# A change to a kernel

A Trainium2 kernel in raw Bass. Each change is traced through the code before it is run; then its result is given, and at the end why.

## The inputs

From the reference program:

~~~python
kernel_name = 'mk_vit_tower_cls_d2_tok_img768_r4_31c7b2'
~~~

The reference program's inputs, by name, type and shape:

~~~text
x: float32 [32, 3, 128, 128]
cls_tok: float32 [1, 1, 192]
L0_tok_a1_n1g: float32 [147]
L0_tok_a1_n1b: float32 [147]
L0_tok_a1_kqvw: float32 [147, 192]
L0_tok_a1_kqvb: float32 [192]
L0_tok_a1_projw: float32 [64, 64]
L0_tok_a1_projb: float32 [64]
L0_tok_a1_n2g: float32 [64]
L0_tok_a1_n2b: float32 [64]
L0_tok_a1_w1: float32 [64, 64]
L0_tok_a1_b1: float32 [64]
L0_tok_a1_w2: float32 [64, 64]
L0_tok_a1_b2: float32 [64]
L0_tok_a1_w: float32 [32, 64]
L0_tok_a2_n1g: float32 [576]
L0_tok_a2_n1b: float32 [576]
L0_tok_a2_kqvw: float32 [576, 192]
L0_tok_a2_kqvb: float32 [192]
L0_tok_a2_projw: float32 [64, 64]
L0_tok_a2_projb: float32 [64]
L0_tok_a2_n2g: float32 [64]
L0_tok_a2_n2b: float32 [64]
L0_tok_a2_w1: float32 [64, 64]
L0_tok_a2_b1: float32 [64]
L0_tok_a2_w2: float32 [64, 64]
L0_tok_a2_b2: float32 [64]
L0_tok_a2_w: float32 [32, 64]
L0_tok_proj_w: float32 [576, 192]
L0_tok_proj_b: float32 [192]
L0_attn_QW_w: float32 [192, 192]
L0_attn_QW_b: float32 [192]
L0_attn_KW_w: float32 [192, 192]
L0_attn_KW_b: float32 [192]
L0_attn_VW_w: float32 [192, 192]
L0_attn_VW_b: float32 [192]
L0_attn_OW_w: float32 [192, 192]
L0_attn_OW_b: float32 [192]
L0_ffn_ln1_g: float32 [192]
L0_ffn_ln1_b: float32 [192]
L0_ffn_qkv_w: float32 [576, 192]
L0_ffn_proj_w: float32 [192, 192]
L0_ffn_proj_b: float32 [192]
L0_ffn_ln2_g: float32 [192]
L0_ffn_ln2_b: float32 [192]
L0_ffn_gate_w: float32 [8, 192]
L0_ffn_gate_b: float32 [8]
L0_ffn_w1: float32 [8, 768, 192]
L0_ffn_b1: float32 [8, 768]
L0_ffn_w2: float32 [8, 192, 768]
L0_ffn_b2: float32 [8, 192]
L1_attn_A_w1: float32 [192, 384]
L1_attn_A_b1: float32 [384]
L1_attn_A_w2: float32 [384, 16]
L1_attn_A_b2: float32 [16]
L1_attn_B_w1: float32 [192, 384]
L1_attn_B_b1: float32 [384]
L1_attn_B_w2: float32 [384, 16]
L1_attn_B_b2: float32 [16]
L1_attn_C_w1: float32 [192, 384]
L1_attn_C_b1: float32 [384]
L1_attn_C_w2: float32 [384, 16]
L1_attn_C_b2: float32 [16]
L1_attn_d_w1: float32 [192, 192]
L1_attn_d_b1: float32 [192]
L1_attn_d_w2: float32 [192, 192]
L1_attn_d_b2: float32 [192]
L1_attn_D_param: float32 [192]
L1_attn_log_dt: float32 [192]
L1_ffn_Wg: float32 [8, 192]
L1_ffn_bg: float32 [8]
L1_ffn_W1: float32 [8, 469, 192]
L1_ffn_W2: float32 [8, 469, 192]
L1_ffn_W3: float32 [8, 192, 469]
~~~

## The kernel

This version passes the check below. Parts that the changes do not touch are left out, as marked.

~~~python
from contextlib import ExitStack
import concourse.bass as bass
from concourse import mybir
from concourse.alu_op_type import AluOpType as ALU
ACT = mybir.ActivationFunctionType
F32 = mybir.dt.float32
I32, U32 = mybir.dt.int32, mybir.dt.uint32
AX_X = mybir.AxisListType.X
PARTS = 128
BANK = 512
IMAGES, CHANNELS, SIDE = 32, 3, 128
EMB, FEATS = 64, 32
# ... lines 13 to 15 left out
def spread(ap, axis, n):
    shape = list(ap.shape)
    return ap.unsqueeze(axis).broadcast_to(shape[:axis] + [n] + shape[axis:])
def wait(eng, sem, n):
    if not isinstance(n, int) or n > 0:
        eng.wait_ge(sem, n)
class Stage:
    def __init__(self, nc, ctx, name):
        self.nc, self.ctx, self.name = nc, ctx, name
    def sbuf(self, name, shape, dtype=F32):
        return self.ctx.enter_context(self.nc.sbuf_tensor(f"{self.name}_{name}", shape, dtype))
    def psum(self):
        return self.ctx.enter_context(self.nc.psum_tensor(f"{self.name}_psum", [PARTS, 8 * BANK], F32))
    def sem(self, name):
        return self.nc.alloc_semaphore(name=f"{self.name}_{name}")
# ... lines 31 to 35 left out
class Later:
    KT = [(0, 128), (128, 128), (256, 128), (384, 128), (512, 65)]
    TAPS, DIM_IN = 9, 576
    def __init__(self, nc, ctx, src, w, pw, pb):
        self.nc, self.src, self.w, self.pw, self.pb = nc, src, w, pw, pb
        st = Stage(nc, ctx, "a2w")
# ... lines 42 to 48 left out
        self.mask = st.sbuf("mask", [PARTS, 4])
# ... lines 50 to 58 left out
        self.s_clear, self.s_w, self.s_raw, self.s_brow, self.s_gain, self.s_turn, self.s_wt, self.s_feat = (
            st.sem(n) for n in ("clear", "w", "raw", "brow", "gain", "turn", "wt", "feat"))
        self.s_x = [st.sem(f"x{p}") for p in range(2)]
# ... lines 62 to 172 left out
def patches(nc, name, image, rows_c, dst, w, later):
    quads, tiles, steps = 2, 8, IMAGES
    KERN, MAIN, REM, SLOT = 147, 126, 21, 32
# ... lines 176 to 181 left out
    with ExitStack() as ctx:
        st = Stage(nc, ctx, name)
        ps = st.psum()
# ... lines 185 to 194 left out
        X = [st.sbuf(f"X{p}", [PARTS, 21, 35]) for p in range(2)]
# ... lines 196 to 201 left out
        mask = st.sbuf("mask", [PARTS, 4])
# ... lines 203 to 207 left out
        s = {n: st.sem(n) for n in names}
# ... lines 209 to 231 left out
        def scale(pool, i, p):
# ... lines 233 to 236 left out
            nc.gpsimd.tensor_tensor(R[:, :, 1:1 + REM].rearrange("p t (a b) -> p t a b", b=7), windows(p, 18, 3),
                                    spread(spread(rstd[:], 2, 3), 3, 7), ALU.mult).then_inc(s["tail"], 1)
            wait(pool, s["tm0"], i)
            wait(pool, s["tm1"], i)
            nc.gpsimd.tensor_tensor(H[:].rearrange("p t (a b) -> p t a b", b=7), windows(p, 0, 18),
                                    spread(spread(rstd[:], 2, 18), 3, 7), ALU.mult).then_inc(s["norm"], 1)
        def copy(eng, i, p):
            eng.dma_start(dram(rows_c, i * IMG + 2 * LINE, [(SIDE, CHANNELS), (LINE, SIDE), (1, SIDE)]),
                          dram(image, i * (CHANNELS * SIDE * SIDE), [(SIDE * SIDE, CHANNELS), (SIDE, SIDE), (1, SIDE)])).then_inc(s["copied%d" % p], 16)
# ... lines 246 to 253 left out
        with ExitStack() as ctx2:
            s2 = Stage(nc, ctx2, name + "_prep")
            s_w, s_v, s_id, s_small, s_clear, s_mask, s_raw, s_gain, s_mean, s_wide, s_kq, s_kqs, s_feat, s_wb, s_b1, s_row, s_gb, s_pad = (
                s2.sem(n) for n in ("w", "v", "id", "small", "clear", "mask", "raw", "gain", "mean", "wide", "kq", "kqs", "feat", "wb", "b1", "row", "gb", "pad"))
# ... lines 258 to 306 left out
            def _(act):
                copy(act, 0, 0)
                act.wait_ge(s["edge"], 1)
                for end in (0, SIDE + 2):
                    act.dma_start(dram(rows_c, end * LINE, [(IMG, IMAGES), (1, 2 * LINE)]), zeros[:]).then_inc(s_pad, 16)
# ... lines 312 to 317 left out
            def _(pool):
# ... lines 319 to 334 left out
                nc.gpsimd.memset(mask[:], 1.0).then_inc(s["ones"], 1)
# ... lines 336 to 344 left out
            def _(dve):
# ... lines 346 to 365 left out
                nc.vector.tensor_copy(gbp[:, MAIN:].rearrange("p (r s) -> p r s", s=SLOT)[:, :, 1:1 + REM].rearrange("p r (c x) -> p r c x", c=CHANNELS),
                                      spread(taken[:, 6], 1, 4)).then_inc(s_wide, 1)
# ... lines 368 to 374 left out
                nc.vector.tensor_scalar(W[0:MAIN, 0:3 * EMB], W[0:MAIN, 0:3 * EMB], gbm[0:MAIN, 0:1], None, ALU.mult).then_inc(s_gain, 1)
# ... lines 376 to 382 left out
                nc.vector.tensor_tensor(W[0:MAIN, 0:3 * EMB], W[0:MAIN, 0:3 * EMB], ps[0:MAIN, BANK:BANK + 3 * EMB], ALU.add).then_inc(s_gain, 1)
# ... lines 384 to 399 left out
            def _(pe):
                pe.wait_ge(s_id, 2)
                pe.wait_ge(s_wide, 4)
                nc.tensor.transpose(ps[0:MAIN, 2 * BANK + FEATS:2 * BANK + FEATS + 2], gbp[:, 0:MAIN], ident[0:2, 0:2]).then_inc(s_kq, 1)
                nc.tensor.transpose(ps[:, 2 * BANK + FEATS + 2:2 * BANK + FEATS + 4], gbp[:, MAIN:], ident[0:2, 0:2]).then_inc(s_kq, 1)
# ... lines 405 to 414 left out
                nc.tensor.matmul(main, Call[0:SLOT, 0:MAIN], Wrem[0:SLOT, 0:3 * EMB], start=False, stop=True).then_inc(s_mean, 1)
# ... lines 416 to 418 left out
                nc.tensor.transpose(ps[:, 3 * BANK:3 * BANK + MAIN], W[0:MAIN, 0:2 * EMB], ident[0:MAIN, 0:MAIN]).then_inc(s_kq, 1)
# ... lines 420 to 475 left out
        def _(sp):
            pic = 33 * 33 * EMB
            def border():
                sp.wait_ge(s["zero"], 1)
                sp.dma_start(dram(dst, 0, [(pic, IMAGES), (1, 33 * EMB)]), BDz[:]).then_inc(s["border"], 16)
# ... lines 481 to 509 left out
        def _(pool):
            def body(t, p):
# ... lines 512 to 514 left out
                if live(l):
# ... lines 516 to 519 left out
                    nc.gpsimd.tensor_tensor(yb[:], y[:], spread(b2[:], 1, tiles), ALU.add).then_inc(s["yb"], 1)
# ... lines 521 to 524 left out
        def _(dve):
# ... lines 526 to 528 left out
            nc.vector.tensor_copy(same[:], spread(one[:], 1, 4)).then_inc(s["same"], 1)
            def exponent(i, q):
# ... lines 531 to 536 left out
                nc.vector.tensor_tensor(z[:, :, tl, :].rearrange("p a t f -> p t a f"), KQ[q][:, :, 3 * EMB:COLS].rearrange("p t (a f) -> p t a f", a=2),
                                        spread(xd[:, tl, :], 3, FEATS), ALU.subtract).then_inc(s["z%d" % q], 1)
            def keep_kp(i):
                dve.wait_ge(s["kp"], i + 1)
                wait(dve, s["num"], 2 * i)
                nc.vector.tensor_tensor(BD[:], spread(KP, 1, 4), spread(mask[:], 2, EMB + 1), ALU.mult).then_inc(s["kps"], 1)
            def attend(i, p):
# ... lines 544 to 551 left out
                for b in range(2):
                    nc.vector.tensor_tensor(y[:, 4 * b:4 * b + 4, :], NUM[b][:, :, 0:EMB], spread(rden[:, b, :], 2, EMB), ALU.mult).then_inc(s["ymul"], 1)
# ... lines 554 to 564 left out
            def normalise2(i):
                dve.wait_ge(s["rstd2"], i + 1)
                wait(dve, s["yt"], i)
                nc.vector.tensor_tensor(yn[:], y[:], spread(rstd2[:], 2, EMB), ALU.mult).then_inc(s["norm2"], 1)
# ... lines 569 to 596 left out
        def _(act):
# ... lines 598 to 610 left out
            def body(t, p):
# ... lines 612 to 637 left out
                if live(t):
                    for q in range(quads):
                        act.wait_ge(s["tm%d" % q], t + 1)
                        wait(act, s["kq%d" % q], t)
                        nc.scalar.copy(hT[0:MAIN, q, :], ps[0:MAIN, q * BANK:(q + 1) * BANK]).then_inc(s["th%d" % q], 1)
# ... lines 643 to 652 left out
        def _(pe):
# ... lines 654 to 662 left out
            def turn_main(i, q):
# ... lines 664 to 668 left out
                for j in range(4):
                    last = nc.tensor.transpose(ps[0:MAIN, q * BANK + PARTS * j:q * BANK + PARTS * j + PARTS], H[:, 4 * q + j, :], ident[:])
# ... lines 671 to 676 left out
            def add_mains(i, tiles_):
                for q, j in tiles_:
                    last = nc.tensor.matmul(KQ[q][:, j, :], hT[0:MAIN, q, PARTS * j:PARTS * j + PARTS], W[0:MAIN, :], start=False, stop=True)
# ... lines 680 to 778 left out
DIM, SEQ, HALF = 192, 65, 96
TOKENS = IMAGES * SEQ
TILE, NTILE = 104, 20
def tokens(nc, later, dst, h0, cls, rows, known, ahead):
    tiles, steps, width = 4, IMAGES // 2, 577
# ... lines 784 to 789 left out
    with ExitStack() as ctx:
        st = Stage(nc, ctx, "a2")
        ps = st.psum()
        ident, W, PW, projw1, w1, w2, b1, b2 = later.ident, later.W, later.PW, later.projw1, later.w1, later.w2, later.b1, later.b2
        projb, mask, mhalf, epst, X = later.projb, later.mask, later.mhalf, later.epst, later.X
# ... lines 795 to 821 left out
        s = {n: st.sem(n) for n in names}
# ... lines 823 to 836 left out
        def _(sp):
# ... lines 838 to 866 left out
            sp.dma_start(dram(dst, 0, [(PIC, IMAGES), (1, 17 * EMB)]), later.BDz[0:IMAGES, 0:17 * EMB]).then_inc(s["border"], 16)
            sp.dma_start(dram(dst, 17 * EMB, [(PIC, IMAGES), (17 * EMB, 16), (1, EMB)]),
                         later.BDz[0:IMAGES, 0:16 * EMB].rearrange("p (a b) -> p a b", b=EMB)).then_inc(s["border"], 16)
            sp.dma_start(dram(h0, 0, [(SEQ * DIM, IMAGES), (1, DIM)]), dram(cls, 0, [(0, IMAGES), (1, DIM)])).then_inc(s["cls"], 16)
# ... lines 871 to 885 left out
        def _(pool):
# ... lines 887 to 905 left out
            def bias_v(i):
                pool.wait_ge(s["v"], i + 1)
                wait(pool, s["y"], i)
                nc.gpsimd.tensor_tensor(vp[:], v1[:, :, 0:EMB], spread(projb[:], 1, tiles), ALU.add).then_inc(s["vp"], 1)
            def bias_y(i):
                pool.wait_ge(s["y"], i + 1)
                wait(pool, s["fin"], i)
                nc.gpsimd.tensor_tensor(yb[:], y[:], spread(b2[:], 1, tiles), ALU.add).then_inc(s["yb"], 1)
# ... lines 914 to 922 left out
        def _(dve):
# ... lines 924 to 947 left out
            def exponent(i):
# ... lines 949 to 953 left out
                nc.vector.tensor_tensor(z[:].rearrange("p a t f -> p t a f"), KQ[:, :, 3 * EMB:COLS].rearrange("p t (a f) -> p t a f", a=2),
                                        spread(xd[:], 3, FEATS), ALU.subtract).then_inc(s["z"], 1)
            def keep_kp(i):
                dve.wait_ge(s["kp"], i + 1)
                wait(dve, s["num"], i)
                nc.vector.tensor_tensor(BD[:], spread(KP, 1, 4), spread(mask[:], 2, EMB + 1), ALU.mult).then_inc(s["bd"], 1)
            def attend(i):
# ... lines 961 to 967 left out
                nc.vector.tensor_tensor(y[:], NUM[:, :, 0:EMB], spread(rden[:], 2, EMB), ALU.mult).then_inc(s["ymul"], 1)
# ... lines 969 to 1035 left out
        def _(act):
# ... lines 1037 to 1057 left out
            def keep_kv(i):
                act.wait_ge(s["kv"], i + 1)
                wait(act, s["kp"], i)
                nc.scalar.copy(kvT[:].rearrange("p (i r) f -> p i r f", i=2), spread(KV.rearrange("p (i f) -> p i f", f=FEATS), 2, 2)).then_inc(s["kvs"], 1)
# ... lines 1062 to 1269 left out
HEADS = 12
class AttentionWeights:
    def __init__(self, nc, ctx, name, w, second):
        st = Stage(nc, ctx, name)
# ... lines 1274 to 1278 left out
        self.s_w = st.sem("w")
# ... lines 1280 to 1302 left out
def attention(nc, name, raw, rows, known, stats, w, wts, second, fetch=None, ahead=None):
    HG = 6
    with ExitStack() as ctx:
        st = Stage(nc, ctx, name)
        ident = st.sbuf("ident", [PARTS, PARTS])
        WO = st.sbuf("WO", [HALF + 1, 2, DIM])
        mask = st.sbuf("mask", [HALF, HG])
        qT = st.sbuf("qT", [HALF, 2, TOKENS])
        kT = st.sbuf("kT", [HALF, 2, TOKENS])
        own = st.sbuf("own", [HALF, 2])
# ... lines 1313 to 1318 stand in the diff
            xT = s2.sbuf("xT", [PARTS, 2, TOKENS])
            xn = s2.sbuf("xn", [TILE, NTILE, DIM])
            norm = NormedColumns(nc, s2, ps, None, rows, xT, ident, xn, raw=raw, known=known, halves=False)
            W = s2.sbuf("W", [PARTS, 2, 3 * PARTS + DIM])
            raw, bq, lnb, g = wts.raw, wts.bq, wts.lnb, wts.g
            rawo = s2.sbuf("rawo", [HALF, 2, DIM])
            vb = s2.sbuf("vb", [SEQ, DIM]) if second else wts.vb
            lnbs = s2.sbuf("lnbs", [PARTS, 2, SEQ]) if second else None
# ... lines 1327 to 1332 stand in the diff
            def made(b):
                if b < 2:
                    return ps[:, (WB + b) * BANK:(WB + b) * BANK + COLS]
                return ps[:, (WB + 2) * BANK:(WB + 4) * BANK].rearrange("p (h c) -> p h c", h=2)[:, :, 0:PART]
            def kept(to, b):
# ... lines 1338 to 1345 left out
            def _(pool):
                norm.constants(pool)
                nc.gpsimd.memset(mask[:], 1.0).then_inc(s_mask, 1)
                pool.wait_ge(s_mask, 1)
                nc.gpsimd.affine_select(out=mask[:], in_=mask[:], compare_op=ALU.is_ge, fill=0.0, base=0,
                                        pattern=[[-16, HG]], channel_multiplier=1).then_inc(s_mask, 1)
                pool.wait_ge(s_mask, 2)
                nc.gpsimd.affine_select(out=mask[:], in_=mask[:], compare_op=ALU.is_ge, fill=0.0, base=15,
                                        pattern=[[16, HG]], channel_multiplier=-1).then_inc(s_mask, 1)
# ... lines 1355 to 1358 left out
                for c in range(NCH):
                    pool.wait_ge(s_e, 3 * (c + 1))
                    pool.wait_ge(s_f, 3 * (c + 1))
                    at = slice(COLS * c, COLS * c + COLS)
                    for e in range(2):
                        nc.gpsimd.tensor_scalar(kown[:, :, e, at], kT[:, :, at], own[:, e:e + 1], None, ALU.mult)
            @block.tensor
            def _(pe):
# ... lines 1367 to 1393 left out
                def queries_and_keys(chunk):
# ... lines 1395 to 1397 left out
                    wait(pe, s_e, 3 * c)
# ... lines 1399 to 1415 left out
                for n in range(IMAGES // GROUP):
                    if n == 1:
                        pe.wait_ge(s_e, 3 * NCH)
                        pe.wait_ge(s_f, 3 * NCH)
                    wait(pe, s_vs, 4 * (n - 1))
                    for kb in (1, 0):
                        for i in range(GROUP):
                            k, h, x = i // 4, i % 2, (i % 4) // 2
                            bank = 4 * (n % 2) + 2 * k + h
                            rows_ = slice(EMB * h, EMB * h + EMB) if kb else slice(0, PARTS)
                            at = SEQ * (GROUP * n + i)
                            last = nc.tensor.matmul(ps[0:SEQ, bank * BANK + DIM * x:bank * BANK + DIM * x + DIM], xT[rows_, kb, at:at + SEQ],
# ... lines 1428 to 1433 stand in the diff
                if second:
                    nc.scalar.copy(lnbs[:, 0, :], lnb[:, 0:1].broadcast_to([PARTS, SEQ])).then_inc(s_c, 1)
                    nc.scalar.copy(lnbs[0:EMB, 1, :], lnb[0:EMB, 1:2].broadcast_to([EMB, SEQ])).then_inc(s_c, 1)
                act.wait_ge(s_t, 1)
                turned = ps[:, WB * BANK:(WB + 2) * BANK].rearrange("p (b k c) -> p b k c", k=2, c=PARTS)
# ... lines 1439 to 1453 left out
                    nc.scalar.copy(bq[:], ps[:, 0:3]).then_inc(s_g, 1)
                    nc.scalar.copy(vb[:], ps[0:SEQ, 3 * BANK:3 * BANK + DIM]).then_inc(s_g, 1)
                def last_keys(c):
                    for b in range(3):
                        act.wait_ge(s_qk, 3 * c + b + 1)
# ... lines 1459 to 1464 stand in the diff
                    dve.wait_ge(s_mask, 3)
                    for e in range(2):
                        nc.vector.reduce_sum(own[:, e:e + 1], mask[:, e::2], axis=AX_X).then_inc(s_own, 1)
                norm.normalise(dve, owners)
                wts.arrived(dve)
                if second:
                    dve.wait_ge(s_g, 4)
                for c in range(NCH):
                    for b, to in enumerate((qT[:, 0], qT[:, 1], kT[:, 0])):
                        dve.wait_ge(s_qk, 3 * c + b + 1)
# ... lines 1475 to 1480 stand in the diff
                        bank = 2 * (n % 4) + h
                        nc.vector.tensor_tensor(v[:, 4 * n + h:4 * n + 4:2, :], ps[0:SEQ, bank * BANK:bank * BANK + 2 * DIM].rearrange("p (x c) -> p x c", x=2),
                                                spread(vb[:], 1, 2), ALU.add).then_inc(s_vs, 1)
        with ExitStack() as ctx2:
            s2 = Stage(nc, ctx2, name + "_images")
            ps = s2.psum()
            PAIRS, MAIN, SLOTS = IMAGES // 2, SEQ - 1, HEADS
            LATE = IMAGES * SLOTS // PARTS
            mx = s2.sbuf("mx", [PARTS, SLOTS])
            sums = s2.sbuf("sums", [PARTS, SLOTS])
            rs = [s2.sbuf(f"rs{p}", [PARTS, SLOTS]) for p in range(2)]
            S = [s2.sbuf(f"S{p}", [PARTS, SLOTS, SEQ]) for p in range(2)]
            E = [s2.sbuf(f"E{p}", [PARTS, SLOTS, SEQ]) for p in range(2)]
# ... lines 1494 to 1506 stand in the diff
            bL = ps[0:SEQ, 6 * BANK:6 * BANK + IMAGES * SLOTS]
            bR = ps[:, 7 * BANK:7 * BANK + LATE * SEQ].rearrange("p (b k) -> p b k", k=SEQ)
            block = ctx2.enter_context(nc.Block())
            if ahead:
                @block.sync
# ... lines 1512 to 1514 left out
            def _(pool):
                for t in range(PAIRS + 3):
                    n, m = t - 2, t - 3
                    if 0 <= m < PAIRS:
                        pool.wait_ge(s["lT"], 1)
                        wait(pool, s["av"], m - 1)
                        nc.gpsimd.tensor_copy(pT[m % 2][:, :, :, MAIN], lateP[:, 2 * m * SLOTS:2 * (m + 1) * SLOTS].rearrange("p (n s) -> p s n", n=2)).then_inc(s["late"], 1)
                    if 0 <= n < PAIRS:
                        pool.wait_ge(s["rs"], n + 1)
                        wait(pool, s["pt"], 3 * (n - 1))
# ... lines 1525 to 1532 stand in the diff
                        dve.wait_ge(s["exp"], n + 1)
                        wait(dve, s["rs"], n)
                        nc.vector.reduce_sum(sums[:], E[n % 2][:], axis=AX_X).then_inc(s["sum"], 1)
                        dve.wait_ge(s["sum"], n + 1)
                        wait(dve, s["p"], n - 1)
# ... lines 1538 to 1543 left out
                    if t < PAIRS:
# ... lines 1545 to 1548 left out
                        nc.vector.tensor_tensor(S[t % 2][:].rearrange("p (j x) k -> p j x k", j=3), bS,
                                                spread(mx[:].rearrange("p (j x) -> p j x", j=3), 3, SEQ), ALU.subtract).then_inc(s["sub"], 1)
                    if t == 1:
                        dve.wait_ge(s["lrow"], 1)
                        nc.vector.reduce_max(lmx[:], bR, axis=AX_X).then_inc(s["lmx"], 1)
                        dve.wait_ge(s["lmx"], 1)
                        nc.vector.tensor_tensor(lS[:], bR, spread(lmx[:], 2, SEQ), ALU.subtract).then_inc(s["lsub"], 1)
                    if t == 2:
                        dve.wait_ge(s["lexp"], 1)
                        nc.vector.reduce_sum(lsum[:], lE[:], axis=AX_X).then_inc(s["lsum"], 1)
                        dve.wait_ge(s["lsum"], 1)
                        nc.vector.reciprocal(lrs[:], lsum[:]).then_inc(s["lrs"], 1)
                        dve.wait_ge(s["lrs"], 1)
                        nc.vector.tensor_tensor(lE[:], lE[:], spread(lrs[:], 2, SEQ), ALU.mult).then_inc(s["lp"], 1)
            @block.scalar
            def _(act):
                for t in range(PAIRS + 4):
                    n, m = t - 3, t - 4
                    if 0 <= n < PAIRS:
                        wait(act, s["av"], n - 1)
                        for b in range(3):
                            act.wait_ge(s["pt"], 3 * n + b + 1)
                            nc.scalar.copy(pT[n % 2][:, 4 * b:4 * b + 4, :, 0:MAIN],
                                           ps[0:SEQ, (3 + b) * BANK:(4 + b) * BANK].rearrange("p (s n q) -> p s n q", n=2, q=MAIN)).then_inc(s["pts"], 1)
                    if 0 <= m < PAIRS:
                        act.wait_ge(s["av"], m + 1)
                        wait(act, s["sel"], m)
                        nc.scalar.activation(odd[:], bA[:, :, :, 1, :], ACT.Copy, scale=own[:, 1:2]).then_inc(s["odd"], 1)
                    if t < PAIRS:
                        act.wait_ge(s["sub"], t + 1)
# ... lines 1579 to 1587 stand in the diff
                    if t == 2:
                        act.wait_ge(s["lback"], 1)
                        nc.scalar.copy(lateP[:], bL).then_inc(s["lT"], 1)
            @block.tensor
            def _(pe):
                for t in range(PAIRS + 4):
                    n, m = t - 3, t - 4
                    if t < PAIRS:
                        wait(pe, s["sub"], t)
                        for g in range(2):
                            for i in range(2):
                                at = SEQ * (2 * t + i)
                                for j in range(3):
                                    c = j * BANK + 2 * SEQ * g
                                    last = nc.tensor.matmul(ps[MAIN * i:MAIN * i + MAIN, c:c + 2 * SEQ].rearrange("p (e k) -> p e k", e=2),
# ... lines 1603 to 1617 stand in the diff
                    if t == 2:
                        pe.wait_ge(s["lp"], 1)
                        for b in range(LATE):
                            last = nc.tensor.transpose(bL[:, PARTS * b:PARTS * b + PARTS], lE[:, b, :], ident[:])
                        last.then_inc(s["lback"], 1)
# ... lines 1623 to 1639 left out
        with ExitStack() as ctx2:
            s2 = Stage(nc, ctx2, name + "_last")
            ps = s2.psum()
            s_pr, s_res = s2.sem("pr"), s2.sem("res")
# ... lines 1644 to 1663 left out
class NormedColumns:
# ... lines 1665 to 1668 left out
    def __init__(self, nc, st, ps, src, rows, xT, ident, xn, affine=None, raw=None, known=None, halves=True):
        self.nc, self.ps, self.src, self.rows, self.xT, self.ident, self.xn = nc, ps, src, rows, xT, ident, xn
# ... lines 1671 to 1678 left out
        self.loaded, self.gains, self.ident_done, self.consts, self.stat, self.moment, self.root, self.normed, self.in_psum, self.turned = (
            st.sem("norm_" + n) for n in ("loaded", "gains", "ident", "consts", "stat", "moment", "root", "normed", "in_psum", "turned"))
# ... lines 1681 to 1702 left out
    def normalise(self, dve, meanwhile=None):
# ... lines 1704 to 1719 left out
        for n, (a, b) in enumerate(self.PIECES):
            dve.wait_ge(self.root, n + 1)
            for i in range(a, b):
                nc.vector.tensor_scalar(self.xn[:, i, :], frm[:, i, :], tmp[:, 0, i:i + 1], self.rstd[:, i:i + 1], ALU.subtract, ALU.mult).then_inc(self.normed, 1)
# ... lines 1724 to 1727 left out
    def turn(self, pe, then=None):
        for n in range(self.COPIES):
            g, kb = n // 2, n % 2
            wait(pe, self.turned, n - self.BANKS + 1)
            for j in range(self.PER):
# ... lines 1733 to 1735 left out
                if self.halves:
                    last = self.nc.tensor.transpose(self.ps[0:HALF, c:c + TILE], self.xn[:, tile, HALF * kb:HALF * kb + HALF], self.ident[0:TILE, 0:TILE])
                elif kb == 0:
                    last = self.nc.tensor.transpose(self.ps[:, c:c + TILE], self.xn[:, tile, 0:PARTS], self.ident[0:TILE, 0:TILE])
                else:
                    last = self.nc.tensor.transpose(self.ps[0:EMB, c:c + TILE], self.xn[:, tile, PARTS:DIM], self.ident[0:TILE, 0:TILE])
# ... lines 1742 to 1746 left out
    def copy(self, act, then=None):
        if self.affine:
            act.wait_ge(self.gains, 64)
        for n in range(self.COPIES):
            g, kb = n // 2, n % 2
            act.wait_ge(self.in_psum, n + 1)
            rows = HALF if self.halves else EMB if kb else PARTS
            out = self.xT[0:rows, kb, self.PER * TILE * g:self.PER * TILE * (g + 1)]
            got = self.ps[0:rows, (1 + n % self.BANKS) * BANK:(1 + n % self.BANKS) * BANK + self.PER * TILE]
            if self.affine:
                self.nc.scalar.activation(out, got, ACT.Identity, scale=self.gb[:, 0, kb:kb + 1], bias=self.gb[:, 1, kb:kb + 1]).then_inc(self.turned, 1)
            else:
                last = self.nc.scalar.copy(out, got)
                if kb and not self.halves:
                    last = self.nc.scalar.copy(self.xT[EMB:PARTS, kb, self.PER * TILE * g:self.PER * TILE * (g + 1)], got)
                last.then_inc(self.turned, 1)
            if then and kb == 1 and g >= 1:
                then(g - 1)
        if then:
            then(self.COPIES // 2 - 1)
def state_space(nc, name, rows, score, ys, known, stats, gains, bandc, w, fetch):
    GROUP = 4 * SEQ
    groups = TOKENS // GROUP
    NL1 = 11
    SPAN = SEQ + 1
    COLS = IMAGES * SPAN
    HCOLS = COLS // 2
    NCH = DIM // 8
    UNITS = 2 * NCH
# ... lines 1776 to 1781 left out
    with ExitStack() as ctx:
        st = Stage(nc, ctx, name)
        ident = st.sbuf("ident", [PARTS, PARTS])
        ST = st.sbuf("ST", [HALF + STATE, 2, COLS])
        EW = st.sbuf("EW", [HALF + STATE, NCH, PARTS])
# ... lines 1787 to 1792 left out
        s_rep = [st.sem(f"rep{h}") for h in range(2)]
        s_band = [st.sem(f"band{h}") for h in range(2)]
        s_gw = [[st.sem(f"gw{h}{kb}") for kb in range(2)] for h in range(2)]
# ... lines 1796 to 1804 left out
        with ExitStack() as ctx2:
# ... lines 1806 to 1817 left out
            hid = [s2.sbuf(f"hid{p}", [PARTS, NL1, GROUP]) for p in range(2)]
            wide = s2.sbuf("wide", [TILE, 2, TOKENS])
            ratio = wide[0:HALF]
            xn = s2.sbuf("xn", [TILE, NTILE, DIM])
            ps = s2.psum()
            norm = NormedColumns(nc, s2, ps, None, rows, xT, ident, xn, known=known)
            PER, PIECES = norm.PER, NTILE // norm.PER
            Yg = [t[:].rearrange("p k c -> p (k c)")[:, 0:NTILE * DIM].rearrange("p (i d) -> p i d", d=DIM) for t in (yT, wide)]
            s_ga = [[s2.sem(f"ga{k}{q}") for q in range(PIECES)] for k in range(len(score))]
            s_sum, s_stat, s_row = s2.sem("sum"), s2.sem("stat"), s2.sem("row")
            s_w, s_l1, s_act, s_l2, s_e2, s_dt, s_edge, s_one, s_dtr, s_sel, s_exp, s_cl, s_ln, s_gain, s_skip = (
                s2.sem(n) for n in ("w", "l1", "act", "l2", "e2", "dt", "edge", "one", "dtr", "sel", "exp", "cl", "ln", "gain", "skip"))
# ... lines 1830 to 1832 left out
            def columns_of(g):
                return 2 * ((GROUP * (g + 1) - 1) // (PER * TILE) + 1)
# ... lines 1835 to 1855 left out
            def _(pool):
# ... lines 1857 to 1872 left out
                for kb in range(2):
                    hot = EW[0:HALF, NCH // 2 * kb:NCH // 2 * (kb + 1), :].rearrange("p j (n r) -> p j n r", r=8)
                    nc.gpsimd.affine_select(out=hot, in_=hot, compare_op=ALU.not_equal, fill=-1.0, base=0,
                                            pattern=[[-8, NCH // 2], [0, STATE], [-1, 8]], channel_multiplier=1).then_inc(s_one, 1)
            @block.vector
            def _(dve):
# ... lines 1879 to 1889 left out
                def normalise(q):
                    dve.wait_ge(norm.root, q + 1)
                    for i in range(PER * q, PER * q + PER):
                        nc.vector.tensor_scalar(xn[:, i, :], rows[:, i, :], norm.tmp[:, 0, i:i + 1], norm.rstd[:, i:i + 1], ALU.subtract, ALU.mult).then_inc(norm.normed, 1)
# ... lines 1894 to 1909 left out
                nc.vector.tensor_tensor(EW[HALF:HALF + STATE, :, :].rearrange("p j (n r) -> p j n r", r=8),
                                        spread(dtr[HALF:HALF + STATE, :].rearrange("p (j r) -> p j r", r=8), 2, STATE),
                                        spread(spread(ident[HALF:HALF + STATE, HALF:HALF + STATE], 1, NCH), 3, 8), ALU.mult).then_inc(s_dtr, 1)
                dve.wait_ge(norm.in_psum, norm.COPIES)
                dve.wait_ge(s_w, 16 * NW)
                nc.vector.tensor_tensor(xn[:], xn[:], spread(Db[:], 1, NTILE), ALU.mult).then_inc(s_skip, 1)
                dve.wait_ge(s_skip, 1)
                nc.vector.tensor_tensor(rows[:], rows[:], xn[:], ALU.add).then_inc(s_skip, 1)
# ... lines 1918 to 1932 left out
            def _(pe):
                def turn(n):
                    q, kb = n // 2, n % 2
                    wait(pe, norm.turned, n)
                    for j in range(PER):
                        tile = PER * q + j
                        pe.wait_ge(norm.normed, tile + 1)
                        last = nc.tensor.transpose(turned(n)[:, TILE * j:TILE * j + TILE], xn[:, tile, HALF * kb:HALF * kb + HALF], ident[0:TILE, 0:TILE])
# ... lines 1941 to 1946 left out
                def layer2(g):
                    pe.wait_ge(s_act, NL1 * (g + 1))
                    wait(pe, s_e2, NB2 * g)
                    for k in range(3):
                        for i, (_, slot, ft) in enumerate(slots):
                            last = nc.tensor.matmul(ps[32 * slot:32 * slot + STATE, 4 * BANK:4 * BANK + GROUP], W2[:, i, k, :], hid[g % 2][:, ft + k, :],
# ... lines 1953 to 1955 left out
                    for mb in range(2):
                        for kb in range(2):
                            last = nc.tensor.matmul(ps[0:HALF, (5 + mb) * BANK:(5 + mb) * BANK + GROUP], W2d[:, kb, HALF * mb:HALF * mb + HALF],
                                                    hid[g % 2][0:HALF, 9 + kb, :], start=(kb == 0), stop=(kb == 1))
                        last.then_inc(s_l2, 1)
                for g in range(groups):
                    pe.wait_ge(norm.turned, columns_of(g))
                    for ft in range(NL1):
# ... lines 1964 to 1968 left out
                        for kb in range(2):
                            k = HALF + kb
                            last = nc.tensor.matmul(ps[0:rows_, (n % 4) * BANK:(n % 4) * BANK + GROUP], W1[0:k, kb, c0:c0 + rows_],
                                                    xT[0:k, kb, GROUP * g:GROUP * g + GROUP], start=(kb == 0), stop=(kb == 1))
# ... lines 1973 to 1977 left out
            def _(act):
# ... lines 1979 to 2003 left out
                def evacuate2(g):
# ... lines 2005 to 2007 left out
                    for i, (_, slot, _) in enumerate(slots):
                        p = slice(32 * slot, 32 * slot + STATE)
                        got = ps[p, 4 * BANK:4 * BANK + GROUP].rearrange("p (i c) -> p i c", c=SEQ)
                        if i < 2:
                            nc.scalar.activation(here(BC[p, :]), got, ACT.Identity, bias=b2[p, 0:1]).then_inc(s_e2, 1)
                        else:
                            nc.scalar.activation(ST[p].rearrange("p k (i c) -> p k i c", c=SPAN)[:, :, 4 * g:4 * g + 4, 1:SPAN], spread(got, 1, 2),
                                                 ACT.Abs, bias=b2[p, 0:1]).then_inc(s_e2, 1)
                    for mb in range(2):
                        act.wait_ge(s_l2, NL2 * g + 4 + mb)
                        nc.scalar.activation(ratio[:, mb, GROUP * g:GROUP * (g + 1)], ps[0:HALF, (5 + mb) * BANK:(5 + mb) * BANK + GROUP], ACT.Identity,
                                             bias=b2d[:, mb:mb + 1]).then_inc(s_e2, 1)
                for g in range(groups):
                    for ft in range(NL1):
# ... lines 2022 to 2028 left out
                        nc.scalar.activation(hid[g % 2][0:rows_, ft, :], ps[0:rows_, (n % 4) * BANK:(n % 4) * BANK + GROUP],
# ... lines 2030 to 2041 left out
        with ExitStack() as ctx2:
# ... lines 2043 to 2045 left out
            X = [s2.sbuf(f"X{p}", [PARTS, HCOLS]) for p in range(2)]
# ... lines 2047 to 2049 left out
            s_gr = [s2.sem(f"gr{p}") for p in range(NEWEST)]
            s_e, s_coef, s_x, s_scan, s_prod, s_acc, s_ev, s_lay, s_ld = (
                s2.sem(n) for n in ("e", "coef", "x", "scan", "prod", "acc", "ev", "lay", "ld"))
            E = [ps[:, 3 * p * BANK:3 * p * BANK + HCOLS] for p in range(2)]
            Y = [ps[:, (6 + p) * BANK:(6 + p) * BANK + QUAD] for p in range(2)]
            def unit(n):
                h, j = divmod(n, NCH)
# ... lines 2057 to 2059 left out
            def _(sp):
                def lay_out(e):
                    h, q = divmod(e, NCH // 4)
# ... lines 2063 to 2066 left out
                for n in range(UNITS):
                    h, j, _ = unit(n)
                    if j % (NCH // 2) == 0:
                        sp.wait_ge(s_gw[h][j // (NCH // 2)], 16)
# ... lines 2071 to 2107 left out
            def _(act):
# ... lines 2109 to 2111 left out
                for n in range(UNITS):
                    act.wait_ge(s_e, n + 1)
# ... lines 2114 to 2118 left out
            def _(pe):
                def exponents(n):
                    h, j, _ = unit(n)
                    wait(pe, s_scan, n - 1)
                    for a in range(0, HCOLS, BANK):
                        b = min(a + BANK, HCOLS)
                        last = nc.tensor.matmul(E[n % 2][:, a:b], EW[:, j, :], ST[:, j // (NCH // 2), HCOLS * h + a:HCOLS * h + b], start=True, stop=True)
                    last.then_inc(s_e, 1)
# ... lines 2127 to 2139 left out
        with ExitStack() as ctx2:
            s2 = Stage(nc, ctx2, name + "_last")
            ps = s2.psum()
            s_t, s_res = s2.sem("t"), s2.sem("res")
# ... lines 2144 to 2164 left out
class RawExperts:
    def __init__(self, nc, ctx, name, w, gated, depth):
        st = Stage(nc, ctx, name)
# ... lines 2168 to 2174 left out
        self.s_in = [st.sem(f"in{p}") for p in range(depth)]
# ... lines 2176 to 2187 left out
def experts(nc, name, rows, base, h_out, known, score, xs, ys, w, gated, early):
# ... lines 2189 to 2197 left out
    with ExitStack() as ctx:
        st = Stage(nc, ctx, name)
# ... lines 2200 to 2209 left out
        with ExitStack() as ctx2:
            s2 = Stage(nc, ctx2, name + "_route")
            xT = s2.sbuf("xT", [TILE, 2, TOKENS])
            xn = s2.sbuf("xn", [TILE, NTILE, DIM])
            ps = s2.psum()
            norm = NormedColumns(nc, s2, ps, None, rows, xT, ident, xn, None if gated else (w["lng"], w["lnb"]), known=known)
# ... lines 2216 to 2254 left out
            s_g, s_keep, s_zero, s_gt, s_gts, s_lg, s_cst, s_v, s_oh, s_rank, s_slot, s_exp, s_inv, s_up = (
                s2.sem(n) for n in ("g", "keep", "zero", "gt", "gts", "lg", "cst", "v", "oh", "rank", "slot", "exp", "inv", "up"))
            parts1 = 2 if gated else 1
            s_b, s_t, s_e, s_gate = s2.sem("b"), s2.sem("t"), s2.sem("e"), s2.sem("gate")
# ... lines 2259 to 2272 left out
            def _(sp):
# ... lines 2274 to 2288 left out
                sp.dma_start(dram(xs, XW, [(XW, TILE), (TILE * XW, NTILE), (1, DIM)]), xn[:]).then_inc(s_keep, 16)
# ... lines 2290 to 2315 left out
            def _(pe):
                def body(e):
                    early.arrived(pe, e)
                    for n, (kind, a, kb, ts) in enumerate(jobs):
                        wait(pe, s_e, njobs * e + n - (nbanks - 1))
# ... lines 2321 to 2369 left out
            def _(dve):
# ... lines 2371 to 2397 left out
                for k in range(slots):
                    link(nc.vector.reduce_max(best[k][:], L[:], axis=AX_X))
                    link(nc.vector.tensor_tensor(key[:], L[:], spread(best[k][:], 2, EXPERTS), ALU.is_equal))
                    link(nc.vector.tensor_tensor(key[:], key[:], spread(order[:], 1, NTILE), ALU.mult))
                    link(nc.vector.reduce_max(top[:], key[:], axis=AX_X))
                    link(nc.vector.tensor_tensor(OH[k][:], key[:], spread(top[:], 2, EXPERTS), ALU.is_equal))
# ... lines 2404 to 2415 left out
                link(nc.vector.tensor_tensor(over[:], spread(incl[:, :, NTILE - 1], 2, NTH), spread(thr[:], 1, EXPERTS), ALU.is_gt))
# ... lines 2417 to 2423 left out
                for k in range(slots):
# ... lines 2425 to 2433 left out
                    nc.vector.tensor_tensor(inlane[k], spread(low[:], 2, PARTS), spread(lane[:], 1, NTILE), ALU.is_equal).then_inc(s_slot, 1)
# ... lines 2435 to 2454 left out
            def _(act):
                def body(e):
                    for n, (kind, a, kb, ts) in enumerate(jobs):
                        act.wait_ge(s_t, njobs * e + n + 1)
                        b = (3 + n % nbanks) * BANK
                        if kind == 1:
                            c0 = a * hidden + ts[0][0]
                            k = sum(x[1] for x in ts)
                            if gated and kb:
                                nc.scalar.copy(W1r[EMB * a:EMB * a + EMB, e, 0:k], ps[0:EMB, b:b + k]).then_inc(s_e, 1)
                            elif gated:
                                nc.scalar.copy(W1[:, e, c0:c0 + k], ps[:, b:b + k]).then_inc(s_e, 1)
                            elif kb:
                                p0 = EMB * (ts[0][0] // third)
                                nc.scalar.copy(W1[p0:p0 + EMB, e, hidden:BIAS], ps[0:EMB, b:b + k]).then_inc(s_e, 1)
                            else:
                                nc.scalar.copy(W1[:, e, c0:c0 + k], ps[:, b:b + k]).then_inc(s_e, 1)
                        else:
                            k = ts[0][1]
                            nc.scalar.copy(W2[0:k, a, e, :], ps[0:k, b:b + DIM]).then_inc(s_e, 1)
# ... lines 2475 to 2484 left out
        with ExitStack() as ctx2:
# ... lines 2486 to 2488 left out
            X = [s2.sbuf(f"X{p}", [PARTS, XW]) for p in range(RING)]
# ... lines 2490 to 2496 left out
            s_in = [s2.sem(f"in{p}") for p in range(RING)]
            s_mine = [s2.sem(f"mine{p}") for p in range(RING)]
            s_out = [s2.sem(f"out{p}") for p in range(2)]
            s_gb, s_xt, s_xts, s_xu, s_l1, s_g1, s_g2, s_gt, s_gts, s_l2, s_y = (
                s2.sem(n) for n in ("gb", "xt", "xts", "xu", "l1", "g1", "g2", "gt", "gts", "l2", "y"))
# ... lines 2502 to 2801 left out
~~~

## The check

Each version is built for the chip and then run in the instruction-level simulator with its race detector on. The run must end, and the outputs must be finite and agree with the reference within bounds. A version can fail by a data race, a semaphore race, a deadlock, NaN or inf, wrong values, a read of memory that it has not written, or a refusal by the build. The simulator fills memory that was never written with NaN and refuses most reads of bytes that still belong to an earlier tile.

## Change 1, to the kernel above

~~~diff
--- before.py
+++ after.py
@@ -1313,6 +1313,7 @@
         kown = st.sbuf("kown", [HALF, 2, 2, TOKENS])
         oT = st.sbuf("oT", [HALF + 1, 2, TOKENS])
         v = st.sbuf("v", [SEQ, IMAGES, DIM])
+        lateS = st.sbuf("lateS", [SEQ, IMAGES * HEADS])
         with ExitStack() as ctx2:
             s2 = Stage(nc, ctx2, name + "_prep")
             ps = s2.psum()
@@ -1327,6 +1328,9 @@
             s_w, s_mask, s_own, s_t, s_ts, s_c, s_g, s_qk, s_e, s_f, s_v, s_vs = (
                 s2.sem(n) for n in ("w", "mask", "own", "t", "ts", "c", "g", "qk", "e", "f", "v", "vs"))
             COLS, NCH, WB, VAT = 416, 5, 4, 3 * PARTS
+            lateq = xn[0:HALF].rearrange("p i d -> p (i d)")[:, 0:2 * IMAGES * HG].rearrange("p (g i e) -> p g i e", g=2, i=IMAGES)
+            bL = ps[0:SEQ, 0:IMAGES * HEADS]
+            s_lq, s_lsc = s2.sem("lq"), s2.sem("lsc")
             PART = COLS // 2
             GROUP = 8
             block = ctx2.enter_context(nc.Block())
@@ -1428,6 +1432,13 @@
                                                     W[rows_, kb, VAT:VAT + DIM], start=(kb == 1 and x == 0), stop=(kb == 0 and x == 1), skip_group_check=True)
                             if kb == 0 and i % 4 == 3:
                                 last.then_inc(s_v, 2)
+                pe.wait_ge(s_lq, 1)
+                pe.wait_ge(s_vs, 4 * (IMAGES // GROUP - 1))
+                for i in range(IMAGES):
+                    for g in range(2):
+                        last = nc.tensor.matmul(bL.rearrange("p (i j g e) -> p i g j e", i=IMAGES, j=3, g=2)[:, i, g, :, :], kT[:, g, SEQ * i:SEQ * i + SEQ],
+                                                lateq[:, g, i, :].rearrange("p (j e) -> p j e", j=3), start=True, stop=True)
+                last.then_inc(s_lsc, 1)
             @block.scalar
             def _(act):
                 wts.arrived(act)
@@ -1459,6 +1470,8 @@
                         nc.scalar.activation(kept(kT[32 * b:32 * b + 32, 1, COLS * c:COLS * c + COLS], b), made(b)[HALF:PARTS], ACT.Identity,
                                              bias=bq[HALF:PARTS, b:b + 1]).then_inc(s_f, 1)
                 norm.copy(act, last_keys)
+                act.wait_ge(s_lsc, 1)
+                nc.scalar.copy(lateS[:], bL)
             @block.vector
             def _(dve):
                 def owners():
@@ -1475,6 +1488,8 @@
                         nc.vector.tensor_scalar(kept(to[:, COLS * c:COLS * c + COLS], b), made(b)[0:HALF], bq[0:HALF, b:b + 1], None, ALU.add).then_inc(s_e, 1)
                     if second:
                         norm.keep(dve, norm.PER * c, norm.PER * (c + 1))
+                last = qT[:].rearrange("p g (i s) -> p g i s", s=SEQ)[:, :, :, SEQ - 1]
+                nc.vector.tensor_tensor(lateq, spread(last, 3, HG), spread(spread(mask[:], 1, IMAGES), 1, 2), ALU.mult).then_inc(s_lq, 1)
                 for n in range(IMAGES // 4):
                     dve.wait_ge(s_v, 2 * (n + 1))
                     for h in range(2):
@@ -1494,13 +1509,11 @@
             P = [s2.sbuf(f"P{p}", [PARTS, SLOTS, SEQ]) for p in range(2)]
             pT = [s2.sbuf(f"pT{p}", [SEQ, SLOTS, 2, SEQ]) for p in range(2)]
             odd = s2.sbuf("odd", [HALF, 2, 2, SEQ])
-            lateq = s2.sbuf("lateq", [HALF, 2, IMAGES, HG])
-            lateS = s2.sbuf("lateS", [SEQ, IMAGES * SLOTS])
             lmx, lsum, lrs = (s2.sbuf(n, [PARTS, LATE]) for n in ("lmx", "lsum", "lrs"))
             lS, lE = (s2.sbuf(n, [PARTS, LATE, SEQ]) for n in ("lS", "lE"))
             lateP = s2.sbuf("lateP", [SEQ, IMAGES * SLOTS])
             names = ("sc", "mx", "sub", "exp", "sum", "rs", "p", "pt", "pts", "late", "av", "odd", "sel",
-                     "lq", "lsc", "lcol", "lrow", "lmx", "lsub", "lexp", "lsum", "lrs", "lp", "lback", "lT")
+                     "lrow", "lmx", "lsub", "lexp", "lsum", "lrs", "lp", "lback", "lT")
             s = {n: s2.sem(n) for n in names}
             bS = ps[:, 0:3 * BANK].rearrange("p (j c) -> p j c", j=3)[:, :, 0:4 * SEQ].rearrange("p j (x k) -> p j x k", k=SEQ)
             bA = ps[0:HALF, 6 * BANK:8 * BANK].rearrange("p (n c) -> p n c", n=2)[:, :, 0:4 * SEQ].rearrange("p n (g e q) -> p n g e q", g=2, e=2)
@@ -1525,8 +1538,6 @@
                         nc.gpsimd.tensor_tensor(P[n % 2][:], E[n % 2][:], spread(rs[n % 2][:], 2, SEQ), ALU.mult).then_inc(s["p"], 1)
             @block.vector
             def _(dve):
-                last = qT[:].rearrange("p g (i s) -> p g i s", s=SEQ)[:, :, :, MAIN]
-                nc.vector.tensor_tensor(lateq[:], spread(last, 3, HG), spread(spread(mask[:], 1, IMAGES), 1, 2), ALU.mult).then_inc(s["lq"], 1)
                 for t in range(PAIRS + 5):
                     n, m = t - 2, t - 5
                     if 0 <= n < PAIRS:
@@ -1579,9 +1590,6 @@
                         wait(act, s["p"], t - 1)
                         wait(act, s["sum"], t - 1)
                         nc.scalar.activation(E[t % 2][:], S[t % 2][:], ACT.Exp, scale=0.25).then_inc(s["exp"], 1)
-                    if t == 0:
-                        act.wait_ge(s["lsc"], 1)
-                        nc.scalar.copy(lateS[:], bL).then_inc(s["lcol"], 1)
                     if t == 1:
                         act.wait_ge(s["lsub"], 1)
                         nc.scalar.activation(lE[:], lS[:], ACT.Exp, scale=0.25).then_inc(s["lexp"], 1)
@@ -1603,15 +1611,7 @@
                                                             qT[32 * j:32 * j + 32, g, at:at + MAIN], kown[32 * j:32 * j + 32, g, :, at:at + SEQ],
                                                             start=True, stop=True)
                         last.then_inc(s["sc"], 1)
-                    if t == 0:
-                        pe.wait_ge(s["lq"], 1)
-                        for i in range(IMAGES):
-                            for g in range(2):
-                                last = nc.tensor.matmul(bL.rearrange("p (i j g e) -> p i g j e", i=IMAGES, j=3, g=2)[:, i, g, :, :], kT[:, g, SEQ * i:SEQ * i + SEQ],
-                                                        lateq[:, g, i, :].rearrange("p (j e) -> p j e", j=3), start=True, stop=True)
-                        last.then_inc(s["lsc"], 1)
                     if t == 1:
-                        pe.wait_ge(s["lcol"], 1)
                         for b in range(LATE):
                             last = nc.tensor.transpose(bR[:, b, :], lateS[:, PARTS * b:PARTS * b + PARTS], ident[0:SEQ, 0:SEQ])
                         last.then_inc(s["lrow"], 1)
~~~

### Trace

1. The hunks, in order.
 - Outer scope: `lateS` [65, 384] F32 is allocated beside `v`.
 - Prep names: `lateq` becomes a view of `xn[0:96]`, the first 384 elements of each partition. `bL` is `ps[0:65, 0:384]`, in bank 0. The new semaphores are `s_lq` and `s_lsc`.
 - Prep PE: waits on `s_lq` and `s_vs`, then 64 matmuls into `bL`, then `s_lsc`.
 - Prep ACT: waits on `s_lsc`, then copies `bL` to `lateS`.
 - Prep DVE: after the chunk loop, `last` views `qT`, and a product with `mask` goes into `lateq`, incrementing `s_lq`.
 - Images block: the allocations of `lateq` and `lateS` go, with semaphores `lq`, `lsc`, `lcol`. The DVE product, the ACT copy, the PE matmuls and the wait on `lcol` go too.

2. Space. `lateS` takes 384 × 4 = 1536 bytes per partition and now also lives through prep. The images block loses the 1536 bytes of `lateq`, while `lateS` merely changes owner. The prep total cannot be formed because several allocations are left out, and the growth is small.

3. The view `lateq`. `xn` is [104, 20, 192], so 3840 elements per partition. 2·32·6 = 384 elements are exactly tiles 0 and 1. The shape [96, 2, 32, 6] matches `spread(last, 3, HG)`, which is [96, 2, 32] extended by 6, and `mask` [96, 6] spread to [96, 2, 32, 6]. Shapes agree.
 Does anything still read tiles 0 and 1 of `xn`? The PE transposes in `turn` read them. The DVE has by then waited for `s_qk` up to 3·4+2+1 = 15. The last chunk's matmuls need the columns that come from the later transposes, and the Trainium skill says matmuls complete in program order on TensorE, so the early transposes are finished. `norm.keep` belongs to DVE and its body is left out; its accesses are not judged.

4. Bank 0 in prep. The value loop uses bank `4 * (n % 2) + 2 * k + h`: n=0 uses 0–3, n=1 uses 4–7, n=2 uses 0–3, n=3 uses 4–7. The new wait is `s_vs` ≥ 4·(4−1) = 12. DVE increments `s_vs` twice per step of its eight-step loop, so 12 means steps 0 to 5 are done. Steps 4 and 5 read banks 0–3, which hold group 2. Steps 6 and 7 read banks 4–7. Bank 0 is therefore free of DVE reads when the new matmuls write it.
 Is ACT still in bank 0? Its copy `ps[:, 0:3]` precedes `norm.copy`, and that copy reads banks from 1 up. Its reads of keys use `made(b)`, banks 4 and above; PE waited at n == 1 for `s_f` ≥ 15, which covers all of them. The new block meets no reader there.

5. Operands of the new matmuls. `kT[:, 0]` is written by DVE under `s_e`, and `kT[:, 1]` by ACT under `s_f`. PE at n == 1 executes `pe.wait_ge(s_e, 3 * NCH)` and `pe.wait_ge(s_f, 3 * NCH)`, 15 each, before the new block. `lateq` is covered by `s_lq`. Each output is 6 columns inside bank 0 with `start=True, stop=True`, disjoint from the others; 384 columns fit 512. A later `first_mm` clears only bits, not data, and no group stays open, so the finished columns stay.

6. Deadlock. DVE makes `lateq` after the chunk loop and before waiting on `s_v`. PE waits on `s_lq` after all the value matmuls, which do not need `s_lq`. `s_vs` reaches 12 from groups 0–2, already issued. ACT waits on `s_lsc` last. No cycle appears.

7. The DVE product's inputs. `mask` was written by Pool; `owners` has `dve.wait_ge(s_mask, 3)`. `qT` is written by DVE itself in the loop:
 `for b, to in enumerate((qT[:, 0], qT[:, 1], kT[:, 0]))`, each `tensor_scalar` ending `.then_inc(s_e, 1)`.
 The added lines then read `qT[:].rearrange("p g (i s) -> p g i s", s=SEQ)[:, :, :, SEQ - 1]`. Previously this read stood in the next `nc.Block()`. Is there a wait between the write and the read now?
 Trip c=0: the writes cover columns 0–415. PE's chunk c has `wait(pe, s_e, 3 * c)`, so PE's chunk 1 comes after these three increments, and the DVE's wait for chunk 1's `s_qk` orders chunk 0's writes by way of PE.
 Trip c=3: columns 1248–1663; PE's chunk 4 waits for `s_e` ≥ 12, so when DVE sees `s_qk` ≥ 13, chunks 0–3 have landed.
 Trip c=4: columns 1664–2079. DVE waits `s_qk` ≥ 13, 14, 15, writes `qT[:, 0]`, `qT[:, 1]`, `kT[:, 0]`, bringing `s_e` to 13, 14, 15. No printed wait on DVE asks for `s_e` ≥ 14. The `s_qk` increments of chunk 4 come from PE matmuls that rely on `s_e` ≥ 12 only.
 The read takes columns 65·i + 64. For i=25 that is 1689, and for i=31 it is 2079: seven images per half lie in chunk 4's columns. So the product reads bytes that DVE has just written, with no semaphore between.

8. Does the queue order cover it? The Trainium skill, on the Vector engine, says that its drain does not make a same-engine read-after-write safe, and that the vendor's compiler also treats one as needing a semaphore. It adds that one intervening DVE op removed the stale read in its measurement. Here `kT[:, 0]`'s `tensor_scalar` stands between `qT[:, 1]`'s write and the read. That describes timing on silicon; it is no semaphore ordering for a race detector to follow. The surrounding kernel places waits at such points: `dve.wait_ge(s["sum"], n + 1)` after a DVE `reduce_sum`, `dve.wait_ge(s["lmx"], 1)`, `dve.wait_ge(s_skip, 1)`. For `second`, `norm.keep` intervenes and its waits are left out; without `second` nothing but the loop itself precedes the product. The suspicion stays open as an unordered pair.

9. The rest. `lateS` is written by ACT without an increment, last in its prep stream, and its readers are in the next block, as with Pool's `kown`. In the images block PE at t=1 transposes `lateS` into `bR`, bank 7, without `lcol`. The images `bL` in bank 6 is then first written by the `lback` transposes. The removed names `lq`, `lsc`, `lcol` have no remaining printed use.

10. Weighing. Banks, counts, shapes and lifetimes close. The one fault found is the DVE read of `qT` columns 1664–2079 after DVE's own chunk 4 writes, with `s_e` never awaited on DVE; it is present on every schedule. The forecast is a data race reported on `qT`. The residual doubt is whether the detector takes an intervening DVE instruction as ordering.

Verdict before the run: it fails with a data race (chance of passing: 13 in 100).

### Result

The version failed with a data race.

~~~text
RaceCondition: Single-core race (core 0)
READ(at_qT) without proper synchronization with prior op WRITE(at_qT) which is DVE instruction #2234, but this READ is only synchronized with DVE instructions through #2233.
Prior Instruction I-7407 : DVE TensorScalarPtr wait:S[at_prep_qk]>=13 out=[dt.float32@at_qT_set+1664:[[4160, 96], [1, 416]]] in=[dt.float32@at_prep_psum_set+2048:[[4096, 96], [1, 416]], dt.float32@atw_bq_set:[[3, 96], [1, 1]]] op0=AluOpType.add reverse0=False op1=AluOpType.bypass reverse1=False apply_transpose=False is_tensor_scalar_addr=False is_scalar_tensor_tensor=False is_tensor_tensor_scan=False negate_second_output=False  update:S[at_prep_e]++1
Current Instruction I-7412 : DVE TensorTensor out=[dt.float32@at_prep_xn_set:[[3840, 96], [1, 384]]] in=[dt.float32@at_qT_set+64:[[4160, 96], [65, 64], [0, 6]], dt.float32@at_mask_set:[[6, 96], [0, 2], [0, 32], [1, 6]]] op=AluOpType.mult  update:S[at_prep_lq]++1
~~~

## Trying a fix

Step 7 found it. I-7407 is chunk 4's `qT[:, 0]` write at +1664, raising `s_e` to 13; I-7412 is the `lateq` product, synchronized only through #2233, just before #2234. A DVE wait for `s_e` 15 covers both `qT` writes.

~~~diff
--- before.py
+++ after.py
@@ -1489,4 +1489,5 @@
                     if second:
                         norm.keep(dve, norm.PER * c, norm.PER * (c + 1))
+                dve.wait_ge(s_e, 3 * NCH)
                 last = qT[:].rearrange("p g (i s) -> p g i s", s=SEQ)[:, :, :, SEQ - 1]
                 nc.vector.tensor_tensor(lateq, spread(last, 3, HG), spread(spread(mask[:], 1, IMAGES), 1, 2), ALU.mult).then_inc(s_lq, 1)
~~~

Five chunks give three increments each, so `s_e` reaches exactly 15 from DVE's own earlier instructions; the wait cannot deadlock and orders every `qT` write before the product. No space is added. Remaining doubts are faults the race hid: the left-out body of `norm.keep` against the `xn` view, and the reuse of bank 0 after the value groups. Steps 4 to 6 hold, so a pass is likely. Chance of passing: 87 in 100.

The patched version passed the check.

The patched version passed, so the wait on `s_e` removes the reported race, and no second fault showed; it was not run on a chip. The patch cures the fault and keeps the whole change. The count 15 also takes in the `kT[:, 0]` write, which the product does not read; 14 would cover both `qT` writes. The forecast's doubt about `norm.keep` rested on a left-out body.

## Why change 1 failed

The race report decides the case, in line with the Trainium skill's Vector engine page: program order on DVE does not make a read after its own write safe, and a semaphore does. Before the change, the product stood in the next `nc.Block()`, whose boundary separated it from the writes.

Harm on a chip is unclear and not run: the same page measured stale reads between adjacent DVE ops, but says one intervening op removed them, and here at least the `kT[:, 0]` write intervenes.

The trace in hindsight. The forecast was right, and step 7 decided it. Step 10's residual doubt, whether an intervening DVE instruction counts as ordering for the detector, is settled: at least the `kT[:, 0]` write stands between, and the race was still reported. The bank 0 reuse, the `xn` alias and the `lateS` copy without an increment (steps 3, 4, 9) remain in the patched version, which passed. Step 2 could not form the prep total, and step 3 did not judge `norm.keep`, because of left-out lines.

To carry over. When a Vector read is moved from a later block to just behind the loop that writes its operand, check which increment covers the loop's last trip; waits that order earlier trips through another engine may stop one trip short.
